# A change to a kernel

A Trainium2 kernel in Tile for eight cores. Each change is traced through the code before it is run; then its result is given, and at the end why.

## The inputs

From the reference program:

~~~python
kernel_name = 'mk_seq_preln_d2_jaxref_r4_d866c9'
~~~

The reference program's inputs, by name, type and shape, before any split over the cores:

~~~text
L0_attn_x: bfloat16 [16, 512, 256]
L0_attn_w_qkv: bfloat16 [256, 768]
L0_attn_b_qkv: bfloat16 [768]
L0_attn_w_out: bfloat16 [256, 256]
L0_attn_b_out: bfloat16 [256]
L0_ffn_U1: bfloat16 [256, 64]
L0_ffn_V1: bfloat16 [64, 1024]
L0_ffn_b1: bfloat16 [1024]
L0_ffn_U2: bfloat16 [1024, 64]
L0_ffn_V2: bfloat16 [64, 256]
L0_ffn_b2: bfloat16 [256]
L1_attn_Wqkv: bfloat16 [16, 48]
L1_attn_bqkv: bfloat16 [48]
L1_attn_Wr: bfloat16 [256, 256]
L1_attn_br: bfloat16 [256]
L1_ffn_w_up: bfloat16 [1024, 256]
L1_ffn_w_down: bfloat16 [256, 1024]
~~~

## The kernel

This version passes the check below. Parts that the changes do not touch are left out, as marked.

~~~python
import numpy as np
from concourse import mybir
from concourse.kernels.custom_comms.operand import get_peer_info
from concourse.libnrt import ArmIdentity
F32 = mybir.dt.float32
BF = mybir.dt.bfloat16
ACT = mybir.ActivationFunctionType
ALU = mybir.AluOpType
AX = mybir.AxisListType
# ... lines 10 to 19 stand in the diff
    def load(self):
        nc, ins, cp = self.nc, self.ins, self.cp
        sp, ac = nc.sync, nc.scalar
        self.x = cp.tile([128, 8, 256], BF, name="x_in")
        xs = ins["L0_attn_x"]
        def ldx(s, h, eng):
            eng.dma_start(
# ... lines 27 to 29 left out
        def mat(key, rows, n, eng):
            t = cp.tile([128, rows // 128, n], BF, name="m_" + key)
            eng.dma_start(out=t[:], in_=ins[key][:, :].rearrange("(k p) n -> p k n", p=128))
# ... lines 33 to 38 left out
        self.idf = cp.tile([128, 128], F32, name="idf")
        self.ident = cp.tile([128, 128], BF, name="ident")
        ldx(0, 0, sp)
        ac.dma_start(out=self.idf[:], in_=ident[:, :])
        ldx(0, 1, sp)
        self.wqkv = mat("L0_attn_w_qkv", 256, 768, ac)
        self.bqkv = row("L0_attn_b_qkv", 768, ac)
        self.bq0 = self.wk.tile([128, 768], BF, name="bq0", bufs=1)
        ac.dma_start(out=self.bq0[:], in_=ins["L0_attn_b_qkv"][:].partition_broadcast(128))
# ... lines 48 to 50 left out
        self.wdT = cp.tile([128, 8, 256], BF, name="wdT")
        sp.dma_start_transpose(out=self.wuT[:], in_=ins["L1_ffn_w_up"][:, :])
        sp.dma_start_transpose(out=self.wdT[:], in_=ins["L1_ffn_w_down"][:, :])
        self.mhalf = cp.tile([128, 4], F32, name="mhalf")
        nc.gpsimd.memset(self.mhalf[:], -0.5)
        self.phalf = cp.tile([128, 4], F32, name="phalf")
        nc.gpsimd.memset(self.phalf[:], 0.5)
        self.ones1 = cp.tile([1, 512], BF, name="ones1")
        nc.gpsimd.memset(self.ones1[:], 1.0)
        self.QK = {s: cp.tile([128, 4, 2, 16, 32], BF, name=f"QK{s}") for s in range(2)}
# ... lines 61 to 72 left out
        self.V = {}
        for l in range(2):
            for s in range(2):
                self.V[l, s] = cp.tile([128, 4, 16, 17], BF, name=f"V{l}{s}")
        self.QT = {s: cp.tile([128, 4, 2, 512], BF, name=f"QT{s}") for s in range(2)}
        self.AT = {s: cp.tile([128, 4, 256], BF, name=f"AT{s}") for s in range(2)}
        xt = {s: cp.tile([128, 4, 256], F32, name=f"X{s}") for s in range(2)}
        self.X = {(k, s): xt[s] for k in range(3) for s in range(2)}
        self.xnT = {s: cp.tile([128, 2, 512], BF, name=f"xnT{s}") for s in range(2)}
# ... lines 82 to 84 left out
        self.H = {s: self.QK[s][:].rearrange("p a b c d -> p (a b c d)").rearrange("p (f n) -> p f n", f=8) for s in range(2)}
# ... lines 86 to 92 left out
    def load2(self):
        nc, ins, cp = self.nc, self.ins, self.cp
        sp = nc.sync
# ... lines 96 to 109 left out
        self.wo = mat("L0_attn_w_out", 256, 256)
        self.bo = row("L0_attn_b_out", 256)
        self.U1 = mat("L0_ffn_U1", 256, 64)
        self.V1 = cp.tile([65, 1024], BF, name="V1")
        sp.dma_start(out=self.V1[0:64, :], in_=ins["L0_ffn_V1"][:, :])
        sp.dma_start(out=self.V1[64:65, :], in_=ins["L0_ffn_b1"][:].rearrange("(o n) -> o n", o=1))
        self.U2 = mat("L0_ffn_U2", 1024, 64)
        self.V2 = cp.tile([65, 256], BF, name="V2")
        sp.dma_start(out=self.V2[0:64, :], in_=ins["L0_ffn_V2"][:, :])
        sp.dma_start(out=self.V2[64:65, :], in_=ins["L0_ffn_b2"][:].rearrange("(o n) -> o n", o=1))
        W = ins["L1_attn_Wqkv"]
# ... lines 121 to 123 left out
        for qk in range(2):
# ... lines 125 to 147 left out
        self.bv = cp.tile([128, 16], BF, name="bv")
        sp.dma_start(out=self.bv[:], in_=bq[32:48].partition_broadcast(128))
        self.Wr = mat("L1_attn_Wr", 256, 256)
        self.br = row("L1_attn_br", 256)
# ... lines 152 to 154 left out
    def tern_sum(self):
        nc = self.nc
        self.tsum = self.cp.tile([128, 2], F32, name="tsum")
        for i, w in enumerate((self.wuT, self.wdT)):
            nc.scalar.activation(
                self.y[:].rearrange("p a b -> p (a b)"), w[:].rearrange("p a b -> p (a b)"), ACT.Abs,
                accum_out=self.tsum[:, i:i + 1],
            )
    def tern(self):
        nc, cp = self.nc, self.cp
        ps = self.ps.tile([128, 512], F32, name="mm", tag="mm")
        nc.tensor.matmul(ps[:, 0:2], lhsT=self.onesf[:], rhs=self.tsum[:], start=True, stop=True)
        thr = cp.tile([128, 2], F32, name="thr")
        nthr = cp.tile([128, 2], F32, name="nthr")
        nc.vector.tensor_scalar(thr[:], ps[:, 0:2], 0.5 / (1024 * 256), None, op0=ALU.mult)
        nc.vector.tensor_scalar(nthr[:], ps[:, 0:2], -0.5 / (1024 * 256), None, op0=ALU.mult)
        neg = self.y[:].rearrange("p a b -> p (a b)")
        for i, w in enumerate((self.wuT, self.wdT)):
            wf = w[:].rearrange("p a b -> p (a b)")
            nc.vector.tensor_scalar(neg, wf, nthr[:, i:i + 1], None, op0=ALU.is_lt)
            nc.vector.scalar_tensor_tensor(
                out=wf, in0=wf, scalar=thr[:, i:i + 1], in1=neg, op0=ALU.is_gt, op1=ALU.subtract
            )
    def ln(self, src, s, extra=None, act=False, its=(0, 4)):
        nc, wk = self.nc, self.wk
        a, b = its
        n = b - a
# ... lines 182 to 208 stand in the diff
                    )
                else:
                    (nc.gpsimd if i2 else nc.vector).tensor_scalar(
                        xn[:, it, :], src(it), rs[:, k:k + 1], nb[:, k:k + 1], op0=ALU.mult, op1=ALU.add
                    )
# ... lines 214 to 285 stand in the diff
                    nc.tensor.transpose(
# ... lines 287 to 296 stand in the diff
        (384, ((3, 3, 1), (2, 2, 2))),
    )
    BASE = (0, 384, 896, 1280)
    OFF = {
        (1, 1): 0, (0, 0): 128, (0, 1): 256, (0, 2): 384, (0, 3): 512, (1, 2): 640, (1, 3): 768,
        (3, 3): 896, (2, 2): 1024, (2, 3): 1152,
    }
    CS = ((0,), (1, 2))
    def sc_mm(self, t, s, g, hh, c, rows):
        QT, r0 = self.QT[s], 32 * hh
        off = 0
        for jb, q0, nq in self.CH[c][1]:
            w = 128 * nq
            self.nc.tensor.matmul(
                t[:, off:off + w],
                lhsT=QT[r0:r0 + rows, g, 1, 128 * jb:128 * jb + 128],
                rhs=QT[r0:r0 + rows, g, 0, 128 * q0:128 * q0 + w],
                start=off == 0, stop=True, skip_group_check=True,
            )
            off += w
    def newP(self, l, s, g):
        self.P[l, s, g] = self.pp.tile([128, 4, 1280], BF, name="P", tag="P")
    def den(self, s, g, c):
        nc = self.nc
# ... lines 321 to 342 stand in the diff
            v = P[:, 0:3, a:b]
# ... lines 344 to 353 stand in the diff
        v = P[:, :, o:o + 256]
        nc.gpsimd.affine_select(
            out=v, in_=v, pattern=[[0, 8], [1, 128]], compare_op=ALU.is_gt if strict else ALU.is_ge,
            fill=1.0 if strict else 0.0, base=0, channel_multiplier=-1,
# ... lines 358 to 363 stand in the diff
        if l == 1:
            for i in range(2):
                it = 2 * half + i
                for jb in range(it + 1, 4):
                    nc.tensor.matmul(
                        O[:, i, :, :].rearrange("p h d -> p (h d)"), lhsT=self.onesP[:],
                        rhs=V[:, jb, 4 * g:4 * g + 4, :].rearrange("p h d -> p (h d)"),
                        start=first, stop=True, skip_group_check=True,
                    )
                    first = False
        for hh in range(4):
            h = 4 * g + hh
            P = self.P[l, s, g][:, hh, :]
            for i in range(2):
                it = 2 * half + i
                for jb in range(it + 1):
                    o = self.OFF[jb, it]
                    nc.tensor.matmul(
                        O[:, i, hh, :], lhsT=P[:, o:o + 128], rhs=V[:, jb, h, :],
# ... lines 383 to 393 stand in the diff
        nc.vector.reciprocal(rl[:, 0:n, :], O[:, :, :, 16])
        nc.vector.tensor_tensor(
            self.AT[s][:, a:a + n, 64 * g:64 * g + 64].rearrange("p t (h d) -> p t h d", d=16), O[:, :, :, 0:16],
            rl[:, 0:n, :].unsqueeze(3).to_broadcast([128, n, 4, 16]), op=ALU.mult,
        )
# ... lines 399 to 412 stand in the diff
                    nc.tensor.transpose(
                        pt[:, kt, i2, :], self.AT[s][:, 2 * half + i2, 128 * kt:128 * kt + 128], self.ident[:]
                    )
# ... lines 416 to 421 stand in the diff
                for kt in range(2):
                    nc.tensor.matmul(
                        p[:, i2, :], lhsT=self.atT[s][:, kt, 128 * it:128 * it + 128], rhs=w[:, kt, :],
                        start=kt == 0 and i2 == 0, stop=False, skip_group_check=True,
                    )
                nc.tensor.matmul(
                    p[:, i2, :], lhsT=self.ones1[:, 0:128], rhs=b[:], start=False, stop=True, skip_group_check=True
                )
            nc.vector.tensor_tensor(
# ... lines 431 to 446 stand in the diff
            nc.scalar.activation(H[:, f0:f0 + k, c:c + n], p[:].rearrange("p (k n) -> p k n", n=n), act)
# ... lines 448 to 455 stand in the diff
                p[0:64, 0:n], lhsT=self.U1[:, kt, :], rhs=self.xnT[s][:, kt, c:c + n], start=kt == 0, stop=kt == 1
            )
        nc.vector.tensor_copy(self.PT[s][0:64, c:c + n], p[0:64, 0:n])
        H = self.H[s]
        def mm(dst, f, c, n, st):
            nc.tensor.matmul(
# ... lines 462 to 468 stand in the diff
                p[0:64, 0:n], lhsT=self.U2[:, f, :], rhs=H[:, f, c:c + n], start=f == 0, stop=f == 7
# ... lines 470 to 475 stand in the diff
                nc.tensor.matmul(
                    p[:, i2, :], lhsT=self.QTT[s][:, 128 * it:128 * it + 128], rhs=self.V2[:],
                    start=i2 == 0, stop=True, skip_group_check=True,
                )
            nc.vector.tensor_tensor(
                self.X[1, s][:, 2 * half:2 * half + 2, :], p[:], X[:, 2 * half:2 * half + 2, :], op=ALU.add
            )
    def qkv1(self, s, its=(0, 4)):
# ... lines 484 to 499 stand in the diff
                    p[:, 128 * kt:128 * kt + 128], lhsT=self.xnT[s][:, kt, 128 * it:128 * it + 128], rhs=self.bdv[:],
                    start=kt == 0, stop=True, skip_group_check=True,
                )
            nc.vector.tensor_tensor(
# ... lines 504 to 534 stand in the diff
                nc.tensor.matmul(
# ... lines 536 to 561 stand in the diff
        for g in range(4):
            O = self.op.tile([128, 4, 4, 17], F32, name="O", tag="O")
            first = True
            for it in range(4):
                w = 128 * (it + 1)
                nk = w if l == 0 else 512
                for hh in range(4):
                    r0 = 32 * hh
                    t = self.sp.tile([128, 512], F32, name="sc", tag="dd", bufs=3)
                    nc.tensor.matmul(
                        t[:, 0:w], lhsT=QT[r0:r0 + 16, g, 0, 128 * it:w], rhs=QT[r0:r0 + 16, g, 1, 0:w],
                        start=True, stop=True,
                    )
                    S = sl.tile([128, 512], F32, name="S", tag="S")
                    if l == 0:
                        t2 = self.sp.tile([128, 512], F32, name="sc", tag="den", bufs=2)
# ... lines 578 to 598 left out
                    P = sl.tile([128, 512], BF, name="Pb", tag="Pb")
                    nc.scalar.activation(P[:, 0:nk], S[:, 0:nk], ACT.Exp, scale=0.25, bias=nm[:])
                    pt = self.ps.tile([128, 4, 128], BF, name="tp", tag="mm")
                    for jb in range(nk // 128):
                        nc.tensor.transpose(pt[:, jb, :], P[:, 128 * jb:128 * jb + 128], self.ident[:])
                    PT = sl.tile([128, 4, 128], BF, name="PTs", tag="PTs")
                    nc.vector.tensor_copy(PT[:, 0:nk // 128, :], pt[:, 0:nk // 128, :])
                    for jb in range(nk // 128):
                        nc.tensor.matmul(
                            O[:, it, hh, :], lhsT=PT[:, jb, :], rhs=V[:, jb, 4 * g + hh, :],
                            start=first, stop=True, skip_group_check=True,
                        )
                        first = False
            self.norm(O, s, g, 0, 4)
    def redo(self):
# ... lines 614 to 627 stand in the diff
        nc.vector.tensor_reduce(out=okm[:], in_=self.ok[:].rearrange("p a b -> p (a b)"), axis=AX.X, op=ALU.min)
        ps = self.ps.tile([128, 512], F32, name="mm", tag="mm")
        nc.tensor.matmul(ps[0:1, 0:1], lhsT=okm[:], rhs=self.onesf[:, 0:1], start=True, stop=True)
        self.fl = self.cp.tile([1, 16], F32, name="fl")
        nc.vector.tensor_copy(self.fl[:], ps[0:1, 0:1].to_broadcast([1, 16]))
# ... lines 633 to 638 left out
    def send(self, cc, sem, s, its):
        nc, tc = self.nc, self.tc
        a, b = its
        stage = self.stage[s, a]
        engines = [mybir.EngineType.Pool, mybir.EngineType.SP]
        arms = {}
        for k in range(128):
            arm = ArmIdentity(k, n=128)
            arms[arm.logical] = arm
        for arm in tc.SwitchCoreId(engines, n=128):
            rank = arm.logical % 8
            root = arms[arm.logical - rank]
            mine = self.y[:, 4 * s + a:4 * s + b, :]
            if rank:
                peer = get_peer_info(arm.pa, root.pa)
                cc.remote_dma(
                    stage[rank, :, :], mine.rearrange("p t d -> p (t d)"), remote_sem=sem, pid=peer.peer_pid,
                    routing_id=peer.peer_routing_id, dma_engine_mask=peer.peer_dma_mask,
                )
            else:
                inc = 0
                for r in range(1, 8):
                    inc += bin(get_peer_info(arms[arm.logical + r].pa, root.pa).peer_dma_mask).count("1")
                nc.sync.dma_start(out=self.rows(0, s, a, b), in_=mine)
                cc.wait_inc(sem, inc, acquire=[stage[:, :, :]])
                for r in range(1, 8):
                    nc.sync.dma_start(
                        out=self.rows(r, s, a, b), in_=stage[r, :, :].rearrange("p (t d) -> p t d", d=256)
                    )
    def rows(self, r, s, a, b):
        return self.out[2 * r + s, 128 * a:128 * b, :].rearrange("(t p) d -> p t d", p=128)
    def flags(self, cc, sem):
        nc, wk = self.nc, self.wk
        self.flag()
        cc.remote_dma_broadcast_einops(self.fls[:], self.fl[:], remote_sem=sem, repeat="R p f -> S p R f")
        cc.wait_inc(sem, 16, acquire=[self.fls[:]])
        fm = wk.tile([1, 1], F32, name="fm", bufs=1)
        nc.vector.tensor_reduce(out=fm[:], in_=self.fls[:].rearrange("p a b -> p (a b)"), axis=AX.X, op=ALU.min)
        self.fi = self.cp.tile([1, 1], mybir.dt.int32, name="fi")
        nc.vector.tensor_copy(self.fi[:], fm[:])
    def again(self, rv):
        nc, tc = self.nc, self.tc
        with tc.If(rv < TRIG), tc.sbuf_pool(name="ev", bufs=1) as ev:
            with tc.sbuf_pool(name="sl", bufs=2) as self.sl:
                self.redo()
            every = ev.tile([128, 8, 2048], BF, name="every")
            mine = self.y[:].rearrange("p t d -> p (t d)")
            with tc.collective(replica_groups=[list(range(8))], shared_outs=[every[:]], sems=1) as cc:
                (recv,) = cc.sems
# ... lines 688 to 762 stand in the diff
        with (
            tc.sbuf_pool(name="cp", bufs=1) as self.cp,
            tc.sbuf_pool(name="wk", bufs=2) as self.wk,
            tc.psum_pool(name="ps", bufs=2) as self.ps,
            tc.psum_pool(name="sp", bufs=2) as self.sp,
            tc.psum_pool(name="op", bufs=1) as self.op,
# ... lines 769 to 775 stand in the diff
    K(tc, ins, outs).run()
~~~

## The check

Each version is built for the chip and then run in the instruction-level simulator with its race detector on. The run must end, and the outputs must be finite and agree with the reference within bounds. A version can fail by a data race, a semaphore race, a deadlock, NaN or inf, wrong values, a read of memory that it has not written, or a refusal by the build. The simulator fills memory that was never written with NaN and refuses most reads of bytes that still belong to an earlier tile. Tile gives a tile its slot at its first write; tiles of one tag take their slots in the order in which the code first writes them, while other ready work may be reordered; a deadlock over slots is found when the kernel is built. The race detector takes semaphore waits and drains, with what follows from them, as order. Queue order serves between TensorE's matmuls and transposes, except in the row-tile case below; on another engine it does not order a compute instruction's write after an earlier compute instruction's read, whatever the distance. It also counts as data races, when nothing orders them, two engines on one PSUM bank and 32-partition quadrant, reads included; two matmuls from different row tiles of one tiling mode into one bank and quadrant; and two Pool instructions in which different Q7 cores both read or both write the same 16 partitions, the cores being counted from each operand's start partition. A wait on an engine's compute instruction covers its earlier compute instructions. Most reads of SBUF or PSUM bytes last written under another tensor's name are refused, padding included.

## Change 1, to the kernel above

~~~diff
--- before.py
+++ after.py
@@ -10,10 +10,111 @@
 SEQ = ("core_a", "core_b", "hbm")
 def input_shard_spec():
     return {"L0_attn_x": (SEQ, None, None)}
+SWITCH = 4.0
 SHIFT = 87.0
 SMAX = 174.0
 TRIG = 128
+MANUAL = {mybir.EngineType.Activation, mybir.EngineType.PE, mybir.EngineType.DVE}
 LIMIT = float(np.exp(SMAX - SHIFT - 0.5))
+class Weave:
+    def __init__(self):
+        self.clk = {}
+        self.done = {}
+        self.table = None
+        self.held = {}
+        self.cap = {"O": 1, "mm": 1, "dd": 2}
+    def blocked(self, r):
+        if r[0] == "lock":
+            return self.held.get(r[1], 0) >= self.cap[r[1]]
+        return r[1] not in self.done
+    def run(self, *streams):
+        live = []
+        def start(gen, serial, t):
+            st = [gen, serial, t, None]
+            if advance(st):
+                live.append(st)
+        def advance(st):
+            while True:
+                try:
+                    r = next(st[0])
+                except StopIteration:
+                    return False
+                if isinstance(r, list):
+                    st[3] = r
+                    return True
+                if r[0] in ("need", "lock"):
+                    if self.blocked(r):
+                        st[3] = r
+                        return True
+                    grant(st, r)
+                elif r[0] == "unlock":
+                    self.held[r[1]] -= 1
+                    self.done["free", r[1]] = st[2]
+                elif r[0] == "done":
+                    self.done[r[1]] = self.last if not st[1] else st[2]
+                else:
+                    start(r[1], r[2], self.last if not st[1] else st[2])
+        def grant(st, r):
+            if r[0] == "lock":
+                self.held[r[1]] = self.held.get(r[1], 0) + 1
+                if self.cap[r[1]] == 1:
+                    st[2] = max(st[2], self.done.get(("free", r[1]), 0.0))
+            else:
+                st[2] = max(st[2], self.done[r[1]] + r[2])
+        def plan(st):
+            t = st[2]
+            clk = {}
+            pen = 0
+            for e, c in st[3]:
+                eng = e[0]
+                if eng == "A" and len(e) > 1 and self.table not in (None, e):
+                    c += 1.28
+                    pen = SWITCH
+                b = max(t, clk.get(eng, self.clk.get(eng, 0.0)))
+                t = clk[eng] = b + c
+            return b + pen, t, clk
+        self.last = 0.0
+        for gen, serial in streams:
+            start(gen, serial, 0.0)
+        while live:
+            best = None
+            for st in live:
+                if isinstance(st[3], tuple):
+                    if self.blocked(st[3]):
+                        continue
+                    grant(st, st[3])
+                    st[3] = None
+                    if not advance(st):
+                        live.remove(st)
+                        best = True
+                        break
+                    if isinstance(st[3], tuple):
+                        best = True
+                        break
+                b, t, clk = plan(st)
+                if best is None or b < best[0] - 1e-9:
+                    best = (b, t, clk, st)
+            if best is True:
+                continue
+            assert best, [x[3] for x in live]
+            b, t, clk, st = best
+            self.clk.update(clk)
+            for e, c in st[3]:
+                if e[0] == "A" and len(e) > 1:
+                    self.table = e
+            self.last = t
+            if st[1]:
+                st[2] = t + 0.12
+            if not advance(st):
+                live.remove(st)
+def drain(gen):
+    for r in gen:
+        if isinstance(r, tuple) and r[0] == "spawn":
+            drain(r[1])
+def ac(n, k=1, psum=True):
+    return k * (0.055 if psum else 0.095) + n * 0.000833
+def dv(n, k=1, rate=1):
+    return k * 0.067 + n / 960 / rate
 class K:
     def __init__(self, tc, ins, outs):
         self.tc, self.nc, self.ins, self.out = tc, tc.nc, ins, outs[0]
@@ -182,27 +283,36 @@
         mv = wk.tile([128, 4, 2], F32, name="mv", tag="mv", bufs=4)
         st = wk.tile([128, 4, 6], F32, name="st", tag="st", bufs=4)
         for it in range(a, b):
+            yield [("V", 0.34)]
             nc.vector.bn_stats(st[:, it - a, :], src(it))
+        yield [("V", 0.08 * n)]
         for it in range(a, b):
             nc.vector.bn_aggr(mv[:, it - a, :], st[:, it - a, :])
         rs = wk.tile([128, 4], F32, name="rs", tag="rs", bufs=4)
         if act:
+            yield [("Ars", 0.1)]
             nc.scalar.activation(rs[:, 0:n], mv[:, 0:n, 1], ACT.Abs_reciprocal_sqrt, bias=self.eps[:, 0:1])
         else:
+            yield [("P", 0.4 + n * 0.24 * (1 if extra is None else 2))]
             nc.gpsimd.tensor_scalar(rs[:, 0:n], mv[:, 0:n, 1], 1e-5, None, op0=ALU.add)
             nc.gpsimd.tensor_tensor(rs[:, 0:n], rs[:, 0:n], self.mhalf[:, 0:n], op=ALU.pow)
-        if extra is not None:
-            rs = extra(mv, rs, n)
+            if extra is not None:
+                a_ = self.rms(mv, rs, n)
+                yield [("V", 0.6)]
+                rs = extra(a_, rs, n)
         nb = wk.tile([128, 4], F32, name="nb", tag="nb", bufs=4)
+        yield [("V", 0.08)]
         nc.vector.scalar_tensor_tensor(
             out=nb[:, 0:n], in0=mv[:, 0:n, 0], scalar=-1.0, in1=rs[:, 0:n], op0=ALU.mult, op1=ALU.mult
         )
         xn = wk.tile([128, 4, 256], BF, name="xn", tag="xn", bufs=2)
         for half in range(n // 2):
+            yield ("lock", "mm")
             pt = self.ps.tile([128, 2, 2, 128], BF, name="tp", tag="mm")
             for i2 in range(2):
                 k = 2 * half + i2
                 it = a + k
+                yield [("A", 0.3) if i2 and act else ("P", 0.55) if i2 else ("V", 0.3), ("T", 0.25)]
                 if i2 and act:
                     nc.scalar.activation(
                         xn[:, it, :], src(it), ACT.Identity, scale=rs[:, k:k + 1], bias=nb[:, k:k + 1]
@@ -214,72 +324,82 @@
                 for kt in range(2):
                     nc.tensor.transpose(pt[:, kt, i2, :], xn[:, it, 128 * kt:128 * kt + 128], self.ident[:])
             c = 128 * a + 256 * half
+            yield [("V", 0.4)]
             nc.vector.tensor_copy(self.xnT[s][:, :, c:c + 256], pt[:].rearrange("p k i c -> p k (i c)"))
-    def qkv0(self, s, first=False):
-        self.qkv0_ln(s, first)
-        for it in range(4):
-            self.qkv0_mm(s, it)
-        self.qkv0_fin(s)
-    def qkv0_ln(self, s, first=False):
+            yield ("unlock", "mm")
+    def rms(self, mv, rs, n):
+        nc = self.nc
+        a = self.wk.tile([128, 4], F32, name="ra", tag="ra", bufs=2)
+        nc.gpsimd.tensor_tensor(a[:, 0:n], mv[:, 0:n, 1], self.phalf[:, 0:n], op=ALU.pow)
+        nc.gpsimd.tensor_tensor(a[:, 0:n], a[:, 0:n], rs[:, 0:n], op=ALU.mult)
+        return a
+    def qkv0(self, s, fast=False):
         nc, wk = self.nc, self.wk
-        self.fast = fast = s == 0 and first
         if fast:
             nc.gpsimd.tensor_scalar(
                 self.bq0[:, 256:512], self.bq0[:, 256:512], -2.0, 0.0, op0=ALU.mult, op1=ALU.add
             )
-        self.ln(lambda it: self.x[:, 4 * s + it, :], s, act=fast)
-        self.nrm = wk.tile([128, 4, 32], F32, name="nrm", tag="nrm", bufs=2)
-    def qkv0_mm(self, s, it):
-        nc, wk = self.nc, self.wk
-        QK, V, nrm, fast = self.QK[s], self.V[0, s], self.nrm, self.fast
-        for c, (o, n) in enumerate(((0, 512), (512, 256))):
-            p = self.ps.tile([128, 512], F32, name="mm", tag="mm")
-            for kt in range(2):
-                nc.tensor.matmul(
-                    p[:, 0:n], lhsT=self.xnT[s][:, kt, 128 * it:128 * it + 128], rhs=self.wqkv[:, kt, o:o + n],
-                    start=kt == 0, stop=fast and kt == 1,
-                )
-            if not fast:
-                nc.tensor.matmul(
-                    p[:, 0:n], lhsT=self.ones1[:, 0:128], rhs=self.bqkv[:, o:o + n], start=False, stop=True
-                )
-            pv = p[:, 0:n].rearrange("p (h d) -> p h d", d=16)
-            bv = self.bq0[:, o:o + n].rearrange("p (h d) -> p h d", d=16)
-            if c == 0 and fast:
-                nc.vector.tensor_tensor(QK[:, it, 0, :, 0:16], pv[:, 0:16, :], bv[:, 0:16, :], op=ALU.add)
-                nc.vector.scalar_tensor_tensor(
-                    out=QK[:, it, 1, :, 0:16], in0=pv[:, 16:32, :], scalar=-2.0, in1=bv[:, 16:32, :],
-                    op0=ALU.mult, op1=ALU.add,
-                )
-            elif c == 0:
-                nc.vector.tensor_copy(QK[:, it, 0, :, 0:16], pv[:, 0:16, :])
-                nc.scalar.mul(QK[:, it, 1, :, 0:16], pv[:, 16:32, :], -2.0)
-            elif fast:
-                nc.vector.tensor_tensor(V[:, it, :, 0:16], pv[:, 0:16, :], bv[:, 0:16, :], op=ALU.add)
-            else:
-                nc.scalar.copy(V[:, it, :, 0:16], pv[:, 0:16, :])
-        sq = wk.tile([128, 2, 16, 16], F32, name="sq", tag="sq", bufs=2)
-        for qk in range(2):
-            v = QK[:, it, qk, :, 0:16]
-            if fast and qk == 0:
-                nc.scalar.activation(sq[:, qk, :, :], v, ACT.Square)
-            else:
-                nc.gpsimd.tensor_tensor(sq[:, qk, :, :], v, v, op=ALU.mult)
-        nc.vector.tensor_reduce(
-            out=nrm[:, it, :], in_=sq[:].rearrange("p q h d -> p (q h) d"), axis=AX.X, op=ALU.add
-        )
-    def qkv0_fin(self, s):
-        nc, wk = self.nc, self.wk
-        QK, V, nrm, fast = self.QK[s], self.V[0, s], self.nrm, self.fast
+        yield from self.ln(lambda it: self.x[:, 4 * s + it, :], s, act=fast)
+        nrm = wk.tile([128, 4, 32], F32, name="nrm", tag="nrm", bufs=2)
+        QK, V = self.QK[s], self.V[0, s]
+        for it in range(4):
+            for c, (o, n) in enumerate(((0, 512), (512, 256))):
+                yield [("T", n * 0.0018), ("V", 0.35 * (2 - c))] if fast else [
+                    ("T", n * 0.003), *([] if c else [("V", 0.35)]), ("A", 0.27)]
+                p = self.ps.tile([128, 512], F32, name="mm", tag="mm")
+                for kt in range(2):
+                    nc.tensor.matmul(
+                        p[:, 0:n], lhsT=self.xnT[s][:, kt, 128 * it:128 * it + 128], rhs=self.wqkv[:, kt, o:o + n],
+                        start=kt == 0, stop=fast and kt == 1,
+                    )
+                if not fast:
+                    nc.tensor.matmul(
+                        p[:, 0:n], lhsT=self.ones1[:, 0:128], rhs=self.bqkv[:, o:o + n], start=False, stop=True
+                    )
+                pv = p[:, 0:n].rearrange("p (h d) -> p h d", d=16)
+                bv = self.bq0[:, o:o + n].rearrange("p (h d) -> p h d", d=16)
+                if c == 0 and fast:
+                    nc.vector.tensor_tensor(QK[:, it, 0, :, 0:16], pv[:, 0:16, :], bv[:, 0:16, :], op=ALU.add)
+                    nc.vector.scalar_tensor_tensor(
+                        out=QK[:, it, 1, :, 0:16], in0=pv[:, 16:32, :], scalar=-2.0, in1=bv[:, 16:32, :],
+                        op0=ALU.mult, op1=ALU.add,
+                    )
+                elif c == 0:
+                    nc.vector.tensor_copy(QK[:, it, 0, :, 0:16], pv[:, 0:16, :])
+                    nc.scalar.mul(QK[:, it, 1, :, 0:16], pv[:, 16:32, :], -2.0)
+                elif fast:
+                    nc.vector.tensor_tensor(V[:, it, :, 0:16], pv[:, 0:16, :], bv[:, 0:16, :], op=ALU.add)
+                else:
+                    nc.scalar.copy(V[:, it, :, 0:16], pv[:, 0:16, :])
+            sq = wk.tile([128, 2, 16, 16], F32, name="sq", tag="sq", bufs=2)
+            yield [("A", 0.3)] if fast else [("P", 1.3)]
+            for qk in range(2):
+                v = QK[:, it, qk, :, 0:16]
+                if fast and qk == 0:
+                    nc.scalar.activation(sq[:, qk, :, :], v, ACT.Square)
+                else:
+                    nc.gpsimd.tensor_tensor(sq[:, qk, :, :], v, v, op=ALU.mult)
+            yield [("V", 0.6)]
+            nc.vector.tensor_reduce(
+                out=nrm[:, it, :], in_=sq[:].rearrange("p q h d -> p (q h) d"), axis=AX.X, op=ALU.add
+            )
         lo = wk.tile([128, 4, 32], F32, name="lo", tag="lo", bufs=2)
-        for qk, o in ((0, 16), (1, 19)):
-            n_, l_ = nrm[:, :, 16 * qk:16 * qk + 16], lo[:, :, 16 * qk:16 * qk + 16]
-            sl = [QK[:, :, qk, :, o + j] for j in range(3)]
-            nc.vector.tensor_copy(sl[0], n_)
-            nc.vector.tensor_tensor(l_, n_, sl[0], op=ALU.subtract)
-            nc.vector.tensor_copy(sl[1], l_)
-            nc.vector.tensor_tensor(sl[2], l_, sl[1], op=ALU.subtract)
+        yield [("V", 1.2)]
+        for step in range(4):
+            for qk, o in ((0, 16), (1, 19)):
+                n_, l_ = nrm[:, :, 16 * qk:16 * qk + 16], lo[:, :, 16 * qk:16 * qk + 16]
+                sl = [QK[:, :, qk, :, o + j] for j in range(3)]
+                if step == 0:
+                    nc.vector.tensor_copy(sl[0], n_)
+                elif step == 1:
+                    nc.vector.tensor_tensor(l_, n_, sl[0], op=ALU.subtract)
+                elif step == 2:
+                    nc.vector.tensor_copy(sl[1], l_)
+                else:
+                    nc.vector.tensor_tensor(sl[2], l_, sl[1], op=ALU.subtract)
         for g in range(4):
+            alt = fast and g % 2
+            yield [("T", 0.9), ("A", 0.9) if alt else ("V", 0.6)]
             pt = self.ps.tile([128, 2, 512], BF, name="tp", tag="mm")
             for qk in range(2):
                 for it in range(4):
@@ -287,10 +407,11 @@
                         pt[:, qk, 128 * it:128 * it + 128],
                         QK[:, it, qk, 4 * g:4 * g + 4, :].rearrange("p h d -> p (h d)"), self.ident[:],
                     )
-            if fast and g % 2:
+            if alt:
                 nc.scalar.copy(self.QT[s][:, g, :, :], pt[:])
             else:
                 nc.vector.tensor_copy(self.QT[s][:, g, :, :], pt[:])
+            yield ("done", ("QT", s, g))
     CH = (
         (384, ((1, 1, 1), (0, 0, 2))),
         (512, ((0, 2, 2), (1, 2, 2))),
@@ -321,22 +442,27 @@
         P = self.P[0, s, g]
         n = self.CH[c][0]
         for hh in range(4):
+            yield [("T", 0.15), ("Ars", ac(n))]
             t = self.sp.tile([128, 512], F32, name="sc", tag="den", bufs=2)
             self.sc_mm(t, s, g, hh, c, 22)
             nc.scalar.activation(
                 P[:, hh, self.BASE[c]:self.BASE[c + 1]], t[:, 0:n], ACT.Abs_reciprocal_sqrt, bias=self.eps[:, 1:2]
             )
+        yield ("done", ("D", s, g, c))
     def dots(self, s, g, half):
         nc = self.nc
-        P = self.P[0, s, g]
         for c in self.CS[half]:
             n = self.CH[c][0]
+            yield ("need", ("D", s, g, c), 0.2)
+            P = self.P[0, s, g]
             for hh in (3, 0, 1, 2):
+                yield [("T", 0.15), ("V", dv(n))]
                 t = self.sp.tile([128, 512], F32, name="sc", tag="dd", bufs=3)
                 self.sc_mm(t, s, g, hh, c, 16)
                 v = P[:, hh, self.BASE[c]:self.BASE[c + 1]]
                 nc.vector.tensor_tensor(v, t[:, 0:n], v, op=ALU.mult)
         a, b = (0, 384) if half == 0 else (384, 1280)
+        yield [("V", dv(1536, 1, 2) if half == 0 else dv(2688, 1, 2))]
         if half:
             v = P[:, 3, a:b]
             nc.gpsimd.tensor_tensor(v, v, v, op=ALU.mult)
@@ -344,10 +470,14 @@
         else:
             v = P[:, :, a:b]
         nc.vector.tensor_tensor(v, v, v, op=ALU.mult)
+        yield [("V", dv(1536 if half == 0 else 2688, 1, 4))]
         nc.vector.tensor_scalar(v, v, SMAX * 4, None, op0=ALU.min)
+        yield ("done", ("T", s, g, half, 0))
         if half:
             v = P[:, 3, a:b]
+            yield [("V", dv(896, 1, 4))]
             nc.vector.tensor_scalar(v, v, SMAX * 4, None, op0=ALU.min)
+        yield ("done", ("T", s, g, half, 1))
     def diag(self, P, half, strict):
         nc = self.nc
         o = 896 * half
@@ -358,6 +488,12 @@
         )
     def pv(self, l, s, g, half):
         nc, wk = self.nc, self.wk
+        yield [("P", 1.25)]
+        self.diag(self.P[l, s, g], half, l == 1)
+        if l == 1:
+            yield ("need", ("V1", s), 0.2)
+        yield ("lock", "O")
+        yield [("T", 0.4 + 0.6 * half)]
         V = self.V[l, s]
         O = self.op.tile([128, 2, 4, 17], F32, name="O", tag="O")
         first = True
@@ -383,11 +519,14 @@
                         start=first, stop=True, skip_group_check=True,
                     )
                     first = False
+        yield [("V", 0.55)]
         rl = self.norm(O, s, g, 2 * half, 2)
         nc.gpsimd.tensor_scalar(
             self.ok[:, 8 * l + 4 * s + g, 8 * half:8 * half + 8], rl[:, 0:2, :].rearrange("p a b -> p (a b)"),
             1.0 / LIMIT, None, op0=ALU.is_ge,
         )
+        yield ("unlock", "O")
+        yield ("done", ("pv", l, s, g, half))
     def norm(self, O, s, g, a, n):
         nc, wk = self.nc, self.wk
         rl = wk.tile([128, 4, 4], F32, name="rl", tag="rl", bufs=3)
@@ -399,14 +538,17 @@
         return rl
     def ex(self, s, g, half):
         nc = self.nc
-        P = self.P[0, s, g]
-        for v in ((P[:, :, 0:384],) if half == 0 else (P[:, 0:2, 384:1280], P[:, 2:4, 384:1280])):
+        for k in range(1 + half):
+            yield ("need", ("T", s, g, half, k if half else 1), 0.15)
+            P = self.P[0, s, g]
+            v = P[:, 2 * k:2 * k + 2, 384:1280] if half else P[:, :, 0:384]
+            yield [("Aexp", ac(1536 if half == 0 else 1792, 1, False))]
             nc.scalar.activation(v, v, ACT.Exp, scale=0.25, bias=self.shift[:])
-        self.diag(P, half, False)
-        self.pv(0, s, g, half)
+        yield ("spawn", self.pv(0, s, g, half), True)
     def oproj(self, s, w, b, src, dst, halves=(0, 1)):
         nc = self.nc
         for half in halves:
+            yield [("T", 0.45), ("V", 0.4)]
             pt = self.ps.tile([128, 2, 2, 128], BF, name="tp", tag="mm")
             for i2 in range(2):
                 for kt in range(2):
@@ -416,6 +558,7 @@
             nc.vector.tensor_copy(
                 self.atT[s][:, :, 256 * half:256 * half + 256], pt[:].rearrange("p k i c -> p k (i c)")
             )
+            yield [("T", 1.5), ("V", 0.6)]
             p = self.ps.tile([128, 2, 256], F32, name="mm", tag="mm")
             for i2 in range(2):
                 it = 2 * half + i2
@@ -431,16 +574,17 @@
                 dst[:, 2 * half:2 * half + 2, :], p[:], src[:, 2 * half:2 * half + 2, :], op=ALU.add
             )
     def oproj0(self, s, halves=(0, 1)):
-        self.oproj(s, self.wo, self.bo, self.x[:, 4 * s:4 * s + 4, :], self.X[0, s], halves)
+        return self.oproj(s, self.wo, self.bo, self.x[:, 4 * s:4 * s + 4, :], self.X[0, s], halves)
     def oproj1(self, s, halves=(0, 1)):
-        self.oproj(s, self.Wr, self.br, self.X[1, s], self.X[2, s], halves)
-    def up(self, s, its, mm, act):
+        return self.oproj(s, self.Wr, self.br, self.X[1, s], self.X[2, s], halves)
+    def up(self, s, its, mm, act, tab):
         nc = self.nc
         H = self.H[s]
         n = 128 * (its[1] - its[0])
         c = 128 * its[0]
         k = 512 // n
         for f0 in range(0, 8, k):
+            yield [("T", 0.45), (tab, ac(512))]
             p = self.ps.tile([128, 512], F32, name="mm", tag="mm")
             for i in range(k):
                 mm(p[:, n * i:n * i + n], f0 + i, c, n, i == 0)
@@ -448,8 +592,9 @@
     def ffn0(self, s, its=(0, 4)):
         nc = self.nc
         X = self.X[0, s]
-        self.ln(lambda it: X[:, it, :], s, its=its)
+        yield from self.ln(lambda it: X[:, it, :], s, its=its)
         n, c = 128 * (its[1] - its[0]), 128 * its[0]
+        yield [("T", 0.9 * n / 512), ("V", dv(n))]
         p = self.ps.tile([128, 512], F32, name="mm", tag="mm")
         for kt in range(2):
             nc.tensor.matmul(
@@ -462,7 +607,8 @@
                 dst, lhsT=self.V1[:, 128 * f:128 * f + 128], rhs=self.PT[s][:, c:c + n], start=st, stop=True,
                 skip_group_check=True,
             )
-        self.up(s, its, mm, ACT.Gelu_apprx_tanh)
+        yield from self.up(s, its, mm, ACT.Gelu_apprx_tanh, "Ag0")
+        yield [("T", 2.0 * n / 512), ("V", dv(n))]
         p = self.ps.tile([128, 512], F32, name="mm", tag="mm")
         for f in range(8):
             nc.tensor.matmul(
@@ -470,6 +616,7 @@
             )
         nc.vector.tensor_copy(self.QTT[s][0:64, c:c + n], p[0:64, 0:n])
         for half in range(its[0] // 2, its[1] // 2):
+            yield [("T", 0.6), ("V", 0.6)]
             p = self.ps.tile([128, 2, 256], F32, name="mm", tag="mm")
             for i2 in range(2):
                 it = 2 * half + i2
@@ -484,16 +631,19 @@
         nc = self.nc
         X = self.X[1, s]
         n, c = 128 * (its[1] - its[0]), 128 * its[0]
-        self.ln(lambda it: X[:, it, :], s, its=its)
+        yield from self.ln(lambda it: X[:, it, :], s, its=its)
         for g in range(4):
             for qk in range(2):
+                yield [("T", 0.3), ("V", dv(n))]
                 p = self.ps.tile([128, 512], F32, name="mm", tag="mm")
                 nc.tensor.matmul(
                     p[:, 0:n], lhsT=self.bd[qk, g % 2][:], rhs=self.xnT[s][:, g // 2, c:c + n], start=True, stop=True
                 )
                 nc.vector.tensor_scalar(self.QT[s][:, g, qk, c:c + n], p[:, 0:n], self.bb[qk][:], None, op0=ALU.add)
+            yield ("done", ("QT1", s, g, its[1]))
         V = self.V[1, s]
         for it in range(*its):
+            yield [("T", 0.25), ("V", 0.35)]
             p = self.ps.tile([128, 512], F32, name="mm", tag="mm")
             for kt in range(2):
                 nc.tensor.matmul(
@@ -504,31 +654,28 @@
                 V[:, it, :, 0:16], p[:, 0:256].rearrange("p (h d) -> p h d", d=16),
                 self.bv[:].unsqueeze(1).to_broadcast([128, 16, 16]), op=ALU.add,
             )
+        if its[1] == 4:
+            yield ("done", ("V1", s))
     def sc1(self, s, g, c):
         nc = self.nc
         P = self.P[1, s, g]
         n = self.CH[c][0]
         for hh in range(4):
+            yield [("T", 0.15), ("Aexp", ac(n))]
             k = self.k1 = (self.k1 + 1) % 5
             tag = ("dd", "den")[k % 2]
             t = self.sp.tile([128, 512], F32, name="sc", tag=tag, bufs=(3, 2)[k % 2])
             self.sc_mm(t, s, g, hh, c, 16)
             nc.scalar.activation(P[:, hh, self.BASE[c]:self.BASE[c + 1]], t[:, 0:n], ACT.Exp, scale=0.25)
-    def pv1(self, s, g, half):
-        self.diag(self.P[1, s, g], half, True)
-        self.pv(1, s, g, half)
     def ffn1(self, s, its=(0, 4)):
         nc, wk = self.nc, self.wk
         X = self.X[2, s]
-        def extra(mv, rs, n):
-            a = wk.tile([128, 4], F32, name="ra", tag="ra", bufs=2)
-            nc.gpsimd.tensor_tensor(a[:, 0:n], mv[:, 0:n, 1], self.phalf[:, 0:n], op=ALU.pow)
-            nc.gpsimd.tensor_tensor(a[:, 0:n], a[:, 0:n], rs[:, 0:n], op=ALU.mult)
+        def extra(a, rs, n):
             nc.vector.tensor_scalar(a[:, 0:n], a[:, 0:n], 1e-8, None, op0=ALU.add)
             nc.vector.reciprocal(a[:, 0:n], a[:, 0:n])
             nc.vector.tensor_tensor(a[:, 0:n], a[:, 0:n], rs[:, 0:n], op=ALU.mult)
             return a
-        self.ln(lambda it: X[:, it, :], s, extra, its=its)
+        yield from self.ln(lambda it: X[:, it, :], s, extra, its=its)
         H = self.H[s]
         def mm(dst, f, c, n, st):
             for kt in range(2):
@@ -536,26 +683,37 @@
                     dst, lhsT=self.wuT[:, kt, 128 * f:128 * f + 128], rhs=self.xnT[s][:, kt, c:c + n],
                     start=st and kt == 0, stop=kt == 1, skip_group_check=True,
                 )
-        self.up(s, its, mm, ACT.Gelu)
+        yield from self.up(s, its, mm, ACT.Gelu, "Ag1")
         for it in range(*its):
-            p = self.ps.tile([128, 512], F32, name="mm", tag="mm")
-            for f in range(8):
-                hb = H[:, f, 128 * it:128 * it + 128]
-                nc.tensor.matmul(p[:, 0:256], lhsT=hb, rhs=self.wdT[:, f, :], start=f == 0, stop=f == 7,
-                                 skip_group_check=True)
-                nc.tensor.matmul(p[:, 256:384], lhsT=hb, rhs=hb, start=False, stop=f == 7, skip_group_check=True)
-            junk = wk.tile([128, 128], F32, name="junk", tag="junk", bufs=2)
-            ss = wk.tile([128, 1], F32, name="ss", tag="ss", bufs=2)
-            nc.vector.tensor_tensor(junk[:], p[:, 256:384], self.idf[:], op=ALU.mult)
-            nc.vector.tensor_reduce(out=ss[:], in_=junk[:], axis=AX.X, op=ALU.add)
-            r = wk.tile([128, 1], F32, name="rr", tag="rr", bufs=2)
-            nc.vector.tensor_scalar(r[:], ss[:], 1.0 / 1024, None, op0=ALU.mult)
-            nc.gpsimd.tensor_tensor(r[:], r[:], self.phalf[:, 0:1], op=ALU.pow)
-            nc.vector.tensor_scalar(r[:], r[:], 1e-8, None, op0=ALU.add)
-            nc.vector.reciprocal(r[:], r[:])
-            nc.vector.scalar_tensor_tensor(
-                out=self.y[:, 4 * s + it, :], in0=p[:, 0:256], scalar=r[:], in1=X[:, it, :], op0=ALU.mult, op1=ALU.add
-            )
+            yield ("spawn", self.down(s, it), True)
+    def down(self, s, it):
+        nc, wk = self.nc, self.wk
+        X, H = self.X[2, s], self.H[s]
+        yield ("lock", "dd")
+        yield [("T", 1.9)]
+        p = self.sp.tile([128, 512], F32, name="sc", tag="dd", bufs=3)
+        for f in range(8):
+            hb = H[:, f, 128 * it:128 * it + 128]
+            nc.tensor.matmul(p[:, 0:256], lhsT=hb, rhs=self.wdT[:, f, :], start=f == 0, stop=f == 7,
+                             skip_group_check=True)
+            nc.tensor.matmul(p[:, 256:384], lhsT=hb, rhs=hb, start=False, stop=f == 7, skip_group_check=True)
+        junk = wk.tile([128, 128], F32, name="junk", tag="junk", bufs=2)
+        ss = wk.tile([128, 1], F32, name="ss", tag="ss", bufs=2)
+        r = wk.tile([128, 1], F32, name="rr", tag="rr", bufs=2)
+        yield [("V", 0.5)]
+        nc.vector.tensor_tensor(junk[:], p[:, 256:384], self.idf[:], op=ALU.mult)
+        nc.vector.tensor_reduce(out=ss[:], in_=junk[:], axis=AX.X, op=ALU.add)
+        nc.vector.tensor_scalar(r[:], ss[:], 1.0 / 1024, None, op0=ALU.mult)
+        yield [("P", 0.6)]
+        nc.gpsimd.tensor_tensor(r[:], r[:], self.phalf[:, 0:1], op=ALU.pow)
+        yield [("V", 0.5)]
+        nc.vector.tensor_scalar(r[:], r[:], 1e-8, None, op0=ALU.add)
+        nc.vector.reciprocal(r[:], r[:])
+        nc.vector.scalar_tensor_tensor(
+            out=self.y[:, 4 * s + it, :], in0=p[:, 0:256], scalar=r[:], in1=X[:, it, :], op0=ALU.mult, op1=ALU.add
+        )
+        yield ("unlock", "dd")
+        yield ("done", ("y", s, it))
     def attn_max(self, l, s):
         nc, sl = self.nc, self.sl
         QT, V = self.QT[s], self.V[l, s]
@@ -614,14 +772,14 @@
         nc = self.nc
         for s in range(2):
             self.qk_ones(s)
-            self.qkv0(s)
+            drain(self.qkv0(s))
             self.attn_max(0, s)
-            self.oproj0(s)
-            self.ffn0(s)
-            self.qkv1(s)
+            drain(self.oproj0(s))
+            drain(self.ffn0(s))
+            drain(self.qkv1(s))
             self.attn_max(1, s)
-            self.oproj1(s)
-            self.ffn1(s)
+            drain(self.oproj1(s))
+            drain(self.ffn1(s))
     def flag(self):
         nc, wk = self.nc, self.wk
         okm = wk.tile([128, 1], F32, name="okm", bufs=1)
@@ -688,75 +846,87 @@
                 cc.remote_dma_broadcast_einops(every[:], mine, remote_sem=recv, repeat="R p f -> S p R f")
                 cc.wait_inc(recv, 16, acquire=[every[:]])
             self.store(every)
+    def dens(self, s):
+        for g in range(4):
+            yield ("need", ("QT", s, g), 0.2)
+            self.newP(0, s, g)
+            for c in range(3):
+                yield from self.den(s, g, c)
+    def dotss(self, order):
+        for s, g, half in order:
+            yield from self.dots(s, g, half)
+    def exps(self, order):
+        yield ("need", ("D", 1, 3, 2), 0.0)
+        for s, g, half in order:
+            yield from self.ex(s, g, half)
+    def att1(self, s, its, cs):
+        half = its[0] // 2
+        for g in range(4):
+            yield ("need", ("QT1", s, g, its[1]), 0.3)
+            if (1, s, g) not in self.P:
+                self.newP(1, s, g)
+            for c in cs:
+                yield from self.sc1(s, g, c)
+            for h in range(its[0] // 2, its[1] // 2):
+                yield ("spawn", self.pv(1, s, g, h), True)
+    def chain0(self, s, its):
+        halves = range(its[0] // 2, its[1] // 2)
+        for h in halves:
+            for g in range(4):
+                yield ("need", ("pv", 0, s, g, h), 0.2)
+        yield from self.oproj0(s, halves)
+        yield from self.ffn0(s, its)
+        cs = [c for h in halves for c in self.CS[h]]
+        yield ("spawn", self.att1(s, its, cs), False)
+        yield from self.qkv1(s, its)
+    def chain1(self, s, its):
+        halves = range(its[0] // 2, its[1] // 2)
+        for h in halves:
+            for g in range(4):
+                yield ("need", ("pv", 1, s, g, h), 0.2)
+        yield from self.oproj1(s, halves)
+        yield ("need", "tern", 0)
+        yield from self.ffn1(s, its)
+        for it in range(*its):
+            yield ("need", ("y", s, it), 0.1)
+        yield [("P", 0.1)]
+        self.send(self.cc, self.cc.sems[s + its[0] // 2], s, its)
+    def terns(self):
+        yield ("need", ("D", 1, 3, 2), 0.0)
+        yield [("A", 3.6)]
+        self.tern_sum()
+        yield ("need", ("pv", 1, 0, 0, 0), 0.0)
+        yield [("V", 3.0)]
+        self.tern()
+        yield ("done", "tern")
+    def flagss(self):
+        for g in range(4):
+            yield ("need", ("pv", 1, 1, g, 1), 3.0)
+        yield [("V", 0.4)]
+        self.flags(self.cc, self.cc.sems[3])
     def body(self):
         G = range(4)
-        A, B = (0, 2), (2, 4)
+        A, B, W = (0, 2), (2, 4), (0, 4)
         self.k1 = 0
-        self.qkv0(0, True)
         self.load2()
-        self.qkv0_ln(1)
-        for g in G:
-            self.newP(0, 0, g)
-            for c in range(3):
-                self.den(0, g, c)
-            self.qkv0_mm(1, g)
-        self.qkv0_fin(1)
-        for g in G:
-            self.dots(0, g, 0)
-            self.dots(0, g, 1)
-        for g in G:
-            self.newP(0, 1, g)
-            for c in range(3):
-                self.den(1, g, c)
-        self.tern_sum()
-        for g in G:
-            self.ex(0, g, 0)
-            self.ex(0, g, 1)
-        for g in G:
-            self.dots(1, g, 0)
-        for g in G:
-            self.ex(1, g, 0)
-        self.oproj0(0)
-        self.ffn0(0)
-        for g in G:
-            self.dots(1, g, 1)
-        self.qkv1(0)
-        for g in G:
-            self.ex(1, g, 1)
-        for g in G:
-            self.newP(1, 0, g)
-            for c in range(3):
-                self.sc1(0, g, c)
-            self.pv1(0, g, 0)
-            self.pv1(0, g, 1)
-        self.oproj0(1, (0,))
-        self.ffn0(1, A)
-        self.oproj0(1, (1,))
-        self.ffn0(1, B)
-        self.tern()
         outs = [*(t[:, :, :] for t in self.stage.values()), self.fls[:]]
-        with self.tc.collective(replica_groups=[list(range(8))], shared_outs=outs, sems=4) as cc:
-            self.qkv1(1, A)
-            self.oproj1(0)
-            self.ffn1(0)
-            self.qkv1(1, B)
-            self.send(cc, cc.sems[0], 0, (0, 4))
-            for g in G:
-                self.newP(1, 1, g)
-                self.sc1(1, g, 0)
-            for g in G:
-                self.pv1(1, g, 0)
-            self.oproj1(1, (0,))
-            for g in G:
-                self.sc1(1, g, 1)
-                self.sc1(1, g, 2)
-                self.pv1(1, g, 1)
-            self.flags(cc, cc.sems[3])
-            self.oproj1(1, (1,))
-            self.ffn1(1, A)
-            self.send(cc, cc.sems[1], 1, (0, 2))
-            self.ffn1(1, B)
-            self.send(cc, cc.sems[2], 1, (2, 4))
+        with self.tc.collective(replica_groups=[list(range(8))], shared_outs=outs, sems=4) as self.cc:
+            Weave().run(
+                (self.qkv0(0, True), True),
+                (self.qkv0(1), True),
+                (self.dens(0), False),
+                (self.chain0(1, B), True),
+                (self.chain0(1, A), True),
+                (self.chain0(0, W), True),
+                (self.exps([(0, g, h) for g in G for h in (0, 1)] + [(1, g, 0) for g in G] + [(1, g, 1) for g in G]), False),
+                (self.dens(1), False),
+                (self.dotss([(0, g, h) for g in G for h in (0, 1)] + [(1, g, 0) for g in G] + [(1, g, 1) for g in G]), False),
+                (self.chain1(0, W), True),
+                (self.chain1(1, A), True),
+                (self.chain1(1, B), True),
+                (self.terns(), True),
+                (self.flagss(), True),
+            )
     def run(self):
         tc, nc = self.tc, self.nc
         self.P = {}
@@ -769,7 +939,7 @@
         ):
           with tc.sbuf_pool(name="pp", bufs=9) as self.pp:
             self.load()
-            with tc.manual_schedule(engines={mybir.EngineType.Activation}):
+            with tc.manual_schedule(engines=MANUAL):
                 self.body()
           self.again(nc.values_load(self.fi[0:1, 0:1], min_val=0, max_val=128))
 def kernel(tc, ins, outs):
~~~

### Trace

1. Diff in order.
 - Header: `SWITCH`, `MANUAL` (Activation, PE, DVE), class `Weave` (orders generators at build time; caps O 1, mm 1, dd 2), `drain`, `ac`, `dv`.
 - `ln`: yields, `rms` split out of `extra`, lock "mm" around `pt`.
 - `qkv0`: one generator again; the hi/lo split of `nrm` is reordered by `step`.
 - `den`, `dots`, `ex`, `pv`: yields and done/need marks; `diag` moves into `pv`; lock "O".
 - `oproj`, `up`, `ffn0`, `qkv1`, `sc1`: yields; marks "QT1", "V1".
 - `ffn1`: the tail becomes `down`, using `self.sp` tag "dd" under a lock.
 - `redo`: each generator call goes through `drain`.
 - `body`: streams inside one collective; `load2` first; `send` and `flags` take `self.cc`.
 - `run`: `engines=MANUAL`.

2. Does `Weave` run to its end? A stream parks on a tuple until unblocked. "D" marks come from `dens`, "T" from `dotss`, "pv" from spawned `pv`, "y" from `down`, "tern" from `terns`. `exps` needs ("D",1,3,2), which needs only `qkv0(1)`. `terns` needs ("pv",1,0,0,0), reached from `chain0(0)`, which does not need "tern". `live.append` during iteration only adds candidates. No lock holder meets a `need` before its `unlock`. The `assert best` is not reached by a cycle.

3. Do manual orders make a slot cycle? PE, ACT and DVE all follow emission order, so a cycle needs a tile whose release is emitted after the allocation that awaits it.
 - "mm", bufs 2: `ln` holds one `pt` over yields under cap 1; every other user allocates and finishes in one segment. One slot always turns over.
 - "O", bufs 1, cap 1: `unlock` follows `norm`.
 - "dd", bufs 3: `down` holds at most 2, the third serves `dots` and `sc1`. Banks: 2 + 2 + 3 + 1 = 8.
 - "junk", "ss", "rr", bufs 2: first written under the dd lock, at most two live.

4. `xn` has bufs=2 and is first written under the mm lock. A tile outlives the lock only when n=4: `qkv0(0)`, `qkv0(1)`, `chain0(0)`, `chain1(0)`. The two `qkv0` overlap, giving two live. `chain0(0)` comes after both, and n=2 streams free theirs in one lock period, so again two. `mv`, `st`, `rs`, `nb` have 4; at most three norms can overlap. `ra` has 2, for `chain1(0)`, `(1,A)`, `(1,B)`; three windows would have to coincide, while the three wait on successive `pv` marks.

5. "P", bufs 9: layer 0 uses 8. P(1,0,0) takes the ninth; P(1,0,1) follows all `pv(0,0,*)`, already emitted since `chain0(0)` needs them. That frees four, so P(1,0,0..3) leaves one. P(1,1,g) fits if `pv(0,1,g,1)` is emitted by then; that rests on the order examined in step 7.

6. Operands. `down` reads `p` in PSUM on DVE only; the Pool op there touches `r` in SBUF. `rms` is the old pair of Pool ops, in the branch without `act`. In `ex`, k=0 covers heads 0:2 after mark 0, k=1 heads 2:4 after mark 1, set after head 3's clamp. For half 0, `need` uses mark 1. The reordered `step` loop keeps copy, subtract, copy, subtract for each qk. `tern` uses `self.y` as scratch; `down` writes `y` only after "tern".

7. Does `qkv1(1, A)` overwrite keys that layer 0 still reads? It writes `self.QT[s][:, g, qk, c:c + n]`, columns 0:256. `dots(1, g, 1)` chunk 1 reads key blocks 0 and 1, the same columns. `chain0(1, A)` needs only ("pv",0,1,g,0). Nothing explicit orders it after `dots(1,3,1)`; only the model's clock does.
 - Path of A from its last `pv`: `oproj0` about 3 us, `ln` about 3.5, `up` four Gelu steps, U2 and V2 about 2.5, a second `ln` about 3.5, then the QT writes.
 - The Gelu steps carry `SWITCH` = 4.0 while the table is "Aexp". `exps` for (1,g,1) returns about every 6 to 8 us with about 3.2 us of ACT, so A is mostly held there, though a gap above 4 us could let it in.
 - Remaining `dots(1,g,1)` cost about 6 us each on DVE, about 24 in all, do not depend on ACT by then, and are picked whenever their start is least.
 - A's own path is about 16 us plus waiting at Gelu, and its DVE steps share that engine. The last dots is therefore expected to be emitted first, with a thin margin.

8. Does B overtake A? B's `sc1` on chunks 1 and 2 reads A's keys, and "V1" is set by B alone. B waits on `pv(0,1,g,1)`, one round of exps later than A. If both stall at Gelu they tie and B is listed first, but then they alternate. B's first `sc1` pays the 4 us switch while A's projections run, so the keys are written. For V, A's last step starts at about the DVE clock, below V1 + 0.2 where `pv` begins. The order A's rows first holds in the model.

9. `flags` reads `ok` 3 us after `pv(1,1,g,1)`; half 0 of each g is spawned from the earlier `att1(1,A)`, and `att1(0)` earlier still. Semaphores: `s + its[0] // 2` gives 0, 1, 2, and flags 3; each is used once, as before. All ranks emit one same order, so rank 0's waits are met.

10. In `redo`, `drain` skips marks and follows `spawn`, so `down` runs in place with y written per it. `load2` now precedes `qkv0(0)`; lines 96 to 109 and 125 to 147 are left out, and the printed ones are loads.

11. Weighing: memory hazards on emitted order are Tile's to guard, so races are unlikely. Slots turn over. The riskiest access is A's write into `QT[1]` before the last `dots(1,g,1)`; it is closed only by the Gelu penalty in `return b + pen, t, clk` and the length of A's chain. If that order slips, the result is finite but wrong. The forecast leans to a pass.

Verdict before the run: it passes the check (chance of passing: 64 in 100).

### Result

The version read memory that it had not written, or went out of bounds.

~~~text
concourse.bass_interp.WorkerFailure: Worker process crashed during simulation: 1 (exit code 1), 2 (exit code 1), 3 (exit code 1), 4 (exit code 1), 5 (exit code 1), 6 (exit code 1), 7 (exit code 1), 8 (exit code 1)
Worker 1 raised RuntimeError: Attempt to read data for sbuf tensor ok_171 (id: 42) accessed memory that's partially uninitialized
(The other workers' errors are in this exception's `raised`, and on stderr.)
~~~

## Trying a fix

Every worker's read of `ok` met bytes never written. `pv` writes eight columns of one row of `ok` per (l, s, g, half); `flag` reduces all of it. `flagss` waits only for ("pv", 1, 1, g, 1), so other layer-1 writes may be emitted after the read. `chain0(1, B)` is listed first; if both chains leave Gelu together, `att1(1, B)` enters `live` first, and `plan` ties on ACT go to it. Its half 1 can then finish before half 0 of sequence 1. Likely that order occurred; the message names no columns. The repair must wait for all layer-1 marks; layer 0 follows through `chain0`. The same reliance on the clock is mended for keys, for `V1`, and for A's overwrite of `QT[1]` before the last dots.

~~~diff
--- before.py
+++ after.py
@@ -492,5 +492,7 @@
         self.diag(self.P[l, s, g], half, l == 1)
         if l == 1:
-            yield ("need", ("V1", s), 0.2)
+            if s == 1:
+                yield ("need", ("V1", s, 2), 0.2)
+            yield ("need", ("V1", s, 4), 0.2)
         yield ("lock", "O")
         yield [("T", 0.4 + 0.6 * half)]
@@ -655,6 +657,5 @@
                 self.bv[:].unsqueeze(1).to_broadcast([128, 16, 16]), op=ALU.add,
             )
-        if its[1] == 4:
-            yield ("done", ("V1", s))
+        yield ("done", ("V1", s, its[1]))
     def sc1(self, s, g, c):
         nc = self.nc
@@ -863,4 +864,6 @@
         half = its[0] // 2
         for g in range(4):
+            if its[0]:
+                yield ("need", ("QT1", s, g, its[0]), 0.3)
             yield ("need", ("QT1", s, g, its[1]), 0.3)
             if (1, s, g) not in self.P:
@@ -879,4 +882,5 @@
         cs = [c for h in halves for c in self.CS[h]]
         yield ("spawn", self.att1(s, its, cs), False)
+        yield ("need", ("T", s, 3, 1, 1), 0.0)
         yield from self.qkv1(s, its)
     def chain1(self, s, its):
@@ -902,5 +906,7 @@
     def flagss(self):
         for g in range(4):
-            yield ("need", ("pv", 1, 1, g, 1), 3.0)
+            for s in range(2):
+                for h in range(2):
+                    yield ("need", ("pv", 1, s, g, h), 3.0)
         yield [("V", 0.4)]
         self.flags(self.cc, self.cc.sems[3])
~~~

With all sixteen layer-1 marks awaited, each part of `ok` is written before `flag` is emitted. No added need closes a cycle: `dotss` waits only on D marks, and A's projections need nothing from B. Where an order already held, the added needs only raise a start time. The remaining risk is a shifted emission order that meets the nine slots of "P" or the two of `xn` differently, or a value fault that this read hid. A pass is more likely. Chance of passing: 74 in 100.

The patched version passed the check.

The run confirms that the wait for all sixteen layer-1 marks, with the other added needs, cures the read of `ok`; which slice was missing stays unshown, and the version was not run on a chip. The try's "Every worker's read of `ok`" goes beyond the message, which prints only worker 1's error. No run tested the hunks for "QT1", "V1" and "T" alone. The "T" need stands before the norm of `qkv1`, so no step of that norm can be emitted before the last dots. The slots of "P" still rest on modelled order.

## Why change 1 failed

The rule that decides the case is in the message and in Tile's ordering: a read is ordered after writes already emitted, and a producer emitted later cannot serve it. The four old marks, with the layer-0 marks behind them, covered 8 of 32 slices. Before the change every `pv1` call stood in front of `self.flags(cc, cc.sems[3])`. On a chip (not run) the minimum would take stale bytes and leave out real tests against `1.0 / LIMIT`.

The trace in hindsight. Step 9 went wrong: "half 0 of each g is spawned from the earlier `att1(1,A)`, and `att1(0)` earlier still". It took an earlier spawn for an earlier emission, and used a 3 us delay in the planner as an order. Listing the marks that `flagss` needs against the index of `self.ok` would have shown 24 slices with no mark behind them.

Step 11 is right that Tile guards the emitted order, but Tile cannot supply a write emitted after its reader. It also called A's write into `QT[1]` the riskiest access; the access that failed was the read of `self.ok`.

Step 7's "about 6 us each" recounts to 2.40 + 1.87 + 1.47 + 0.77 + 0.30 = 6.8, about 27 for four. The same step's "about 16 us" for A's path leaves out the U1 step of `ffn0`, about 0.8, and the 0.12 that `st[2] = t + 0.12` adds after each of about 25 steps, so the path is nearer 20. Step 8 says that B's `sc1` reads A's keys on chunks 1 and 2; by `CH` only chunk 1 does, since chunk 2 reads key blocks 3 and 2, which are B's own. The patched version puts marks behind that overwrite and behind the key order of step 8.

To carry over. When straight-line emission is replaced by streams ordered by a cost model, list every writer of the bytes that a step reads, and check that each one whose value the step needs is emitted before it, and each one that overwrites those bytes for later use after it, by a mark, by a chain of marks, by the order within one stream or by standing in front of `Weave().run` or of the `spawn` of the later one's own stream; an earlier spawn of the writer or a modelled delay is not an order.
